# A change to a kernel

A Trainium2 kernel in raw Bass. Each change is traced through the code before it is run; then its result is given, and at the end why.

## The inputs

From the reference program:

~~~python
kernel_name = 'mk_conv_seq_d2_conv_nchw128_r2_e094ff'
~~~

The reference program's inputs, by name, type and shape:

~~~text
x: float32 [32, 64, 56, 56]
L0_conv_w1: float32 [64, 64, 3, 3]
L0_conv_gamma1: float32 [64]
L0_conv_beta1: float32 [64]
L0_conv_w2: float32 [64, 64, 3, 3]
L0_conv_gamma2: float32 [64]
L0_conv_beta2: float32 [64]
L1_conv_a: float32 [64]
L1_conv_b: float32 [64]
L1_conv_alpha_table: float32 [32, 8]
L1_conv_mix: float32 [64, 8]
L1_conv_id_gain: float32 [64]
L1_conv_bias: float32 [64]
~~~

## The kernel

This version passes the check below. Parts that the changes do not touch are left out, as marked.

~~~python
from contextlib import ExitStack
import concourse.bass as bass
from concourse import mybir
F32 = mybir.dt.float32
F16 = mybir.dt.float16
BF16 = mybir.dt.bfloat16
I32 = mybir.dt.int32
U16 = mybir.dt.uint16
ALU = mybir.AluOpType
ACT = mybir.ActivationFunctionType
AX = mybir.AxisListType
N, C, H, W = 32, 64, 56, 56
P = 2 * C
PAIRS = N // 2
PX = H * W
HP, WP = H + 2, W + 2
TAPS = 9
ROWS = 8
TILE = ROWS * W
TILES = H // ROWS
EARLY_TILES = 3
EARLY = EARLY_TILES * ROWS + 1
BANK = 512
EPS = 1e-5
SPLIT = 64.0
K = 32
R = 8
CHUNK = PX // 2
CHUNKS = 2 * PAIRS
SUB = CHUNK // 4
QUADS = 4
TABLES = 5
STEPS = 16
CENTRES = STEPS + 1
T_ABS, T_CUBE, T_SQ, T_LIN, T_VAL = range(TABLES)
SIGN_QUADS = (1, 2, 3)
VECTOR_QUADS = (0,)
GROUP = 32
BUFS = 4
SHIFT = 192.0
POINT = 2.0 ** 25
TOP = 33 * POINT - 128
WIDEN = 256.0
# ... lines 44 to 46 left out
def wait_past(eng, sem, count):
    if not isinstance(count, int) or count > 0:
        eng.wait_ge(sem, count)
def in_front(eng, value):
    number = value if not hasattr(value, "offset") else value.offset * 4
    if not isinstance(number, int):
        eng.to_reg(number)
    return value
def convolutions(nc, sem, keep, wts, par_dram, mix_t, alpha_t, x, y1, y2):
    with ExitStack() as ctx:
        def sb(name, shape, dt=F32):
            return ctx.enter_context(nc.sbuf_tensor(name, shape, dt))
        xin = [sb(f"xin{b}", [P, PX]) for b in range(2)]
        split = [[sb(f"split{b}{i}", [P, HP * WP], F16) for i in range(2)] for b in range(2)]
        yout = [sb(f"yout{b}", [P, PX]) for b in range(2)]
        stats = sb("stats", [P, PAIRS * TILES, 6])
        mv = sb("mv", [P, 2])
        mean2 = sb("mean2", [P, 2])
        tmp = sb("tmp", [P, 8])
# ... lines 66 to 68 left out
        row_scale = sb("row_scale", [P, 2])
        mix_sb = sb("mix_sb", [R, P])
        mix_by_group = sb("mix_by_group", [R, 2, P])
        alpha_sb = sb("alpha_sb", [R, K])
        ident4 = sb("ident4", [P, GROUP])
        ctl = sb("ctl", [P, 3, K + 4])
# ... lines 75 to 83 left out
        dhi16 = sb("dhi16", [P, 2, TABLES, QUADS], F16)
        dhi = sb("dhi", [P, 2, TABLES, QUADS])
        dlo = sb("dlo", [P, 2, TABLES, QUADS])
        acc = ctx.enter_context(nc.psum_tensor("acc", [P, TILES, BANK], F32))
        ps_small = ctx.enter_context(nc.psum_tensor("ps_small", [P, BANK], F32))
        par, cst, avg, thr = keep["par"], keep["cst"], keep["avg"], keep["thr"]
        w_loaded = [sem(f"w_loaded{n}") for n in range(2)]
        small_loaded = sem("small_loaded")
        loaded = [sem(f"x_loaded{b}") for b in range(2)]
        stored = [sem(f"y_stored{b}") for b in range(2)]
        early_loaded = sem("early_x_loaded")
        early_normed = sem("early_normed")
        early_hi = sem("early_hi_done")
        early_lo = sem("early_lo_done")
        w_chain = sem("w_chain")
        w_ready = sem("first_weights_ready")
        second_weights_ready = sem("second_weights_ready")
        pool_chain = sem("pool_chain")
        averaging_ready = sem("averaging_ready")
        table_ready = sem("table_ready")
        steps_ready = sem("steps_ready")
        chain = sem("table_chain")
        borders_clear = sem("borders_clear")
        normed = sem("normed")
        hi_done = sem("hi_done")
        lo_done = sem("lo_done")
        tile_done = sem("tile_done")
        evacuated = sem("evacuated")
        counted = sem("counted")
        tail = sem("bn_chain")
        stats_ready = sem("stats_ready")
        mean_ready = sem("mean_ready")
# ... lines 116 to 120 left out
        half_rounds = PAIRS // 2
        x_first = x[0]
        def inner(t, first, end):
            return t[:, :].rearrange("p (h w) -> p h w", h=HP)[:, 1 + first:1 + end, 1:W + 1]
        def rows(t, first, end):
            return t[:, :].rearrange("p (h w) -> p h w", h=H)[:, first:end, :]
        def pieces(g, conv):
            if isinstance(g, int) and g == conv * PAIRS:
                return ((True, 0, EARLY), (False, EARLY, H))
            return ((False, 0, H),)
        def rounds(eng, conv, body):
            first, last = conv * half_rounds, (conv + 1) * half_rounds - 1
            body(first, first)
            with eng.Fori(first + 1, last) as i:
                body(i, None)
            body(last, last)
        def is_last(n):
            return n in (half_rounds - 1, 2 * half_rounds - 1)
        @block.sync
        def _(sp):
            sp.dma_start(xin[0][:, 0:EARLY * W], x[0][:, 0:EARLY * W]).then_inc(early_loaded, 16)
            for half in range(2):
                sp.dma_start(raw[0][half * C:(half + 1) * C, :], wts[0]).then_inc(w_loaded[0], 16)
            sp.dma_start(xin[0][:, EARLY * W:PX], x[0][:, EARLY * W:PX]).then_inc(loaded[0], 16)
            sp.dma_start(xin[1][:, :], x[1]).then_inc(loaded[1], 16)
            for half in range(2):
                sp.dma_start(raw[1][half * C:(half + 1) * C, :], wts[1]).then_inc(w_loaded[1], 16)
                sp.dma_start(par[half * C:(half + 1) * C, :], par_dram).then_inc(small_loaded, 16)
                sp.dma_start(mix_sb[:, half * C:(half + 1) * C], mix_t).then_inc(small_loaded, 16)
                for g in range(4):
                    sp.dma_start(mix_by_group[:, half, g * GROUP:(g + 1) * GROUP],
                                 mix_t[:, half * GROUP:(half + 1) * GROUP]).then_inc(small_loaded, 16)
            sp.dma_start(alpha_sb[:, :], alpha_t).then_inc(small_loaded, 16)
            def body(i, n, src, dst, base):
                if n == 2 * half_rounds - 1:
                    sp.wait_ge(stored[0], 16 * (half_rounds + 1))
                    for half in range(2):
                        px = slice(half * CHUNK, (half + 1) * CHUNK)
                        sp.dma_start(keep["zbuf"][half][:, :], y2[0][:, px]).then_inc(keep["y_loaded"][half], 16)
                        sp.dma_start(keep["lin"][half][:, :], x_first[:, px]).then_inc(keep["x_loaded"][half], 16)
                for b in range(2):
                    g = 2 * i + b
                    if not is_last(n):
                        following = in_front(sp, src[g + 2 - base])
                        sp.wait_ge(lo_done, 2 * g + 2)
                        sp.dma_start(xin[b][:, :], following).then_inc(loaded[b], 16)
                    place = in_front(sp, dst[g - base])
                    sp.wait_ge(evacuated, 2 * g + 2)
                    sp.dma_start(place, yout[b][:, :]).then_inc(stored[b], 16)
                    if n == half_rounds - 1:
                        sp.wait_ge(lo_done, 2 * g + 2)
                        sp.wait_ge(stored[b], 16)
                        sp.dma_start(xin[b][:, :], y1[b]).then_inc(loaded[b], 16)
            rounds(sp, 0, lambda i, n: body(i, n, x, y1, 0))
            for b in range(2):
                sp.wait_ge(stored[b], 16 * half_rounds)
            rounds(sp, 1, lambda i, n: body(i, n, y1, y2, PAIRS))
            for b in range(2):
                sp.wait_ge(stored[b], 32 * half_rounds)
        @block.gpsimd
        def _(pool):
            done = [0]
            def link(ins):
                done[0] += 1
                ins.then_inc(pool_chain, 1)
                pool.wait_ge(pool_chain, done[0])
            link(pool.memset(avg[:, :], 0.0))
            for base in (0, -C, C):
                link(pool.affine_select(out=avg[:, :], in_=avg[:, :], compare_op=ALU.not_equal, fill=0.5,
                                        base=base, pattern=[[-1, P]], channel_multiplier=1))
            pool.memset(tmp[:, 7:8], 0.0).then_inc(averaging_ready, 1)
            link(pool.memset(ident4[:, :], 0.0))
            for g in range(4):
                link(pool.affine_select(out=ident4[:, :], in_=ident4[:, :], compare_op=ALU.not_equal, fill=1.0,
                                        base=-g * GROUP, pattern=[[-1, GROUP]], channel_multiplier=1))
            link(pool.memset(cst[:, CELL_B:CELL_B + 1], SHIFT - 0.5 + 2.0 ** -10))
            for q in range(QUADS):
                for g in range(4):
                    above = SHIFT + 1 + 2 * (4 * q + g)
                    link(pool.memset(thr[g * GROUP:(g + 1) * GROUP, q:q + 1],
                                     0.5 - above if q in SIGN_QUADS else above))
            pool.wait_ge(w_loaded[1], 32)
            link(pool.tensor_scalar(below[1][:, :], raw[1][:, :], 0.0, None, ALU.is_lt))
            link(pool.tensor_scalar(signs[1][:, :], raw[1][:, :], 0.0, None, ALU.is_gt))
            link(pool.tensor_tensor(signs[1][:, :], signs[1][:, :], below[1][:, :], ALU.subtract))
            pool.wait_ge(w_ready, 2)
            for part in range(2):
                pool.tensor_scalar(keep["w"][1][part][:, :], signs[1][:, :], row_scale[:, part:part + 1],
                                   None, ALU.mult).then_inc(second_weights_ready, 1)
            pool.wait_ge(steps_ready, 1)
            for t in range(TABLES):
                for half in range(2):
                    for q in range(QUADS):
                        for part, d in enumerate((dhi, dlo)):
                            link(pool.tensor_scalar(keep["diag"][part][:, half, t, q, :], ident4[:, :],
                                                    d[:, half, t, q:q + 1], None, ALU.mult))
        @block.scalar
        def _(act):
            def hi_parts(g, b, i, conv):
                if not (isinstance(g, int) and g < 2):
                    act.wait_ge(tile_done, TILES * (g - 1))
                for early, first, end in pieces(g, conv):
                    if early and conv == 0:
                        act.wait_ge(early_loaded, 16)
                    else:
                        act.wait_ge(loaded[b], 16 * i + 16)
                    if conv == 1:
                        act.activation(rows(xin[b], first, end), rows(xin[b], first, end), ACT.Relu,
                                       bias=cst[:, BN1_B:BN1_B + 1],
                                       scale=cst[:, BN1_S:BN1_S + 1]).then_inc(early_normed if early else normed, 1)
                        if early:
                            act.wait_ge(early_normed, 1)
                        else:
                            act.wait_ge(normed, g + 1 - PAIRS)
                    for img in range(2):
                        half = slice(img * C, (img + 1) * C)
                        act.activation(inner(split[b][img], first, end)[half], rows(xin[b], first, end)[half],
                                       ACT.Identity, scale=1.0 / SPLIT).then_inc(early_hi if early else hi_done, 1)
            def evacuate(g, b, i):
                wait_past(act, stored[b], 16 * i)
                wait_past(act, counted, TILES * (g - 1))
                for part, (lo, hi) in enumerate(((0, 4), (4, TILES))):
                    act.wait_ge(tile_done, TILES * g + hi)
                    act.activation(yout[b][:, lo * TILE:hi * TILE].rearrange("p (t x) -> p t x", x=TILE),
                                   acc[:, lo:hi, 0:TILE], ACT.Copy).then_inc(evacuated, 1)
            def convolve(conv):
                start = conv * half_rounds
                hi_parts(2 * start, 0, start, conv)
                def body(i, n):
                    hi_parts(2 * i + 1, 1, i, conv)
                    evacuate(2 * i, 0, i)
                    if not is_last(n):
                        hi_parts(2 * i + 2, 0, i + 1, conv)
                    evacuate(2 * i + 1, 1, i)
                rounds(act, conv, body)
                act.wait_ge(var_ready, conv + 1)
                act.activation(tmp[:, 2:3], tmp[:, 1:2], ACT.Sqrt).then_inc(root_ready, 1)
                act.wait_ge(bn_ready, conv + 1)
                if conv == 1:
                    act.wait_ge(spline_ready, 1)
            act.wait_ge(w_chain, 4)
            act.activation(tmp[:, 5:6], row_scale[:, 0:1], ACT.Identity)
            convolve(0)
            convolve(1)
        @block.vector
        def _(dve):
            count = {w_chain: 0, chain: 0, tail: 0}
            def link(ins, of):
                count[of] += 1
                ins.then_inc(of, 1)
                dve.wait_ge(of, count[of])
            for part in range(2):
                link(dve.memset(row_scale[part * C:(part + 1) * C, part:part + 1], SPLIT), w_chain)
                link(dve.memset(row_scale[part * C:(part + 1) * C, 1 - part:2 - part], 1.0), w_chain)
            for t in (*split[0], *split[1]):
                image = t[:, :].rearrange("p (h w) -> p h w", h=HP)
                dve.memset(image[:, 0:HP:HP - 1, :], 0.0).then_inc(borders_clear, 1)
                dve.memset(image[:, 1:H + 1, 0:WP:WP - 1], 0.0).then_inc(borders_clear, 1)
            dve.wait_ge(w_loaded[0], 32)
            link(dve.tensor_scalar(below[0][:, :], raw[0][:, :], 0.0, None, ALU.is_lt), w_chain)
            link(dve.scalar_tensor_tensor(out=signs[0][:, :], in0=raw[0][:, :], scalar=0.0, in1=below[0][:, :],
                                          op0=ALU.is_gt, op1=ALU.subtract), w_chain)
            for part in range(2):
                dve.tensor_scalar(keep["w"][0][part][:, :], signs[0][:, :], row_scale[:, part:part + 1],
                                  None, ALU.mult).then_inc(w_ready, 1)
            def lo_parts(g, b, conv):
                for early, first, end in pieces(g, conv):
                    for img in range(2):
                        if early:
                            dve.wait_ge(early_hi, 2 * conv + img + 1)
                        else:
                            dve.wait_ge(hi_done, 2 * g + img + 1)
                        half = slice(img * C, (img + 1) * C)
                        other = slice((1 - img) * C, (2 - img) * C)
                        dve.scalar_tensor_tensor(out=inner(split[b][img], first, end)[other],
                                                 in0=inner(split[b][img], first, end)[half], scalar=-SPLIT,
                                                 in1=rows(xin[b], first, end)[half], op0=ALU.mult,
                                                 op1=ALU.add).then_inc(early_lo if early else lo_done, 1)
            def take_stats(g, b, base):
                for t in range(TILES):
                    dve.wait_ge(evacuated, 2 * g + 1 + (t >= 4))
                    dve.bn_stats(stats[:, bass.ds(TILES * (g - base) + t, 1), :],
                                 yout[b][:, t * TILE:(t + 1) * TILE]).then_inc(counted, 1)
            def tables():
                def col(c):
                    return cst[:, c:c + 1]
                def odd(first):
                    return ctl[:, :, first:first + 2 * CENTRES - 1:2]
                dve.wait_ge(table_ready, 1)
                link(dve.tensor_copy(ctl[:, :, 2:K + 2], ps_small[:, 0:3 * K].rearrange("p (l k) -> p l k", l=3)),
                     chain)
                for to, at in ((0, 2), (1, 2), (K + 2, K + 1), (K + 3, K + 1)):
                    link(dve.tensor_copy(ctl[:, :, to:to + 1], ctl[:, :, at:at + 1]), chain)
                link(dve.tensor_reduce(amax[:, :], ctl[:, :, :], AX.X, ALU.max, apply_absolute_value=True), chain)
# ... lines 315 to 345 left out
                link(dve.tensor_tensor(keep["first"][:, :], coef[:, 0, :, 0], halves[:, :], ALU.add), chain)
# ... lines 347 to 365 left out
            def spline_constants():
                def col(c):
                    return cst[:, c:c + 1]
# ... lines 369 to 376 left out
                first = keep["first"][:, T_VAL:T_VAL + 1]
                dve.tensor_tensor(first, first, t, ALU.add).then_inc(spline_ready, 1)
                dve.wait_ge(spline_ready, 1)
            def norm(conv, s, gamma):
                dve.wait_ge(counted, (conv + 1) * PAIRS * TILES)
                dve.bn_aggr(mv[:, :], stats[:, :, :]).then_inc(stats_ready, 1)
                dve.wait_ge(mean_ready, conv + 1)
                link(dve.tensor_copy(mean2[:, :], ps_small[:, 128:130]), tail)
                link(dve.tensor_tensor(tmp[:, 0:1], mv[:, 0:1], mean2[:, 0:1], ALU.subtract), tail)
                link(dve.tensor_tensor(tmp[:, 0:1], tmp[:, 0:1], tmp[:, 0:1], ALU.mult), tail)
                link(dve.tensor_scalar(tmp[:, 0:1], tmp[:, 0:1], EPS, None, ALU.add), tail)
                dve.tensor_tensor(tmp[:, 1:2], tmp[:, 0:1], mean2[:, 1:2], ALU.add).then_inc(var_ready, 1)
                dve.wait_ge(root_ready, conv + 1)
                root, r, t = tmp[:, 2:3], tmp[:, 3:4], tmp[:, 4:5]
# ... lines 391 to 399 left out
            for conv, (s, gamma) in enumerate(((BN1_S, GAMMA1), (BN2_S, GAMMA2))):
                base = conv * PAIRS
                lo_parts(base, 0, conv)
                def body(i, n):
                    lo_parts(2 * i + 1, 1, conv)
                    take_stats(2 * i, 0, base)
                    if not is_last(n):
                        lo_parts(2 * i + 2, 0, conv)
                    take_stats(2 * i + 1, 1, base)
                    if n == 0:
                        tables()
                rounds(dve, conv, body)
                norm(conv, s, gamma)
            spline_constants()
        @block.tensor
        def _(pe):
            def conv_pair(g, b, weights, conv):
                apart = len(pieces(g, conv)) > 1
                if apart:
                    pe.wait_ge(early_lo, 2 * conv + 2)
                else:
                    pe.wait_ge(lo_done, 2 * g + 2)
                for t in range(TILES):
                    if apart and t == EARLY_TILES:
                        pe.wait_ge(lo_done, 2 * g + 2)
                    wait_past(pe, evacuated, 2 * (g - 1) + 1 + (t >= 4))
                    for tap in range(TAPS):
                        dy, dx = divmod(tap, 3)
                        for img in range(2):
                            src_rows = split[b][img][:, :].rearrange("p (h w) -> p h w", h=HP)
                            mm = pe.matmul(acc[img * C:(img + 1) * C, t, 0:TILE],
                                           weights[img][:, tap * C:(tap + 1) * C],
                                           src_rows[:, t * ROWS + dy:t * ROWS + dy + ROWS, dx:dx + W],
                                           start=(tap == 0), stop=(tap == TAPS - 1))
                    mm.then_inc(tile_done, 1)
            pe.wait_ge(w_ready, 2)
            pe.wait_ge(borders_clear, 8)
            for conv in range(2):
                def body(i, n):
                    for b in range(2):
                        conv_pair(2 * i + b, b, keep["w"][conv], conv)
                    if n == 0:
                        pe.wait_ge(small_loaded, 13 * 16)
                        for l, mix in enumerate((mix_sb[:, :], mix_by_group[:, 0, :], mix_by_group[:, 1, :])):
                            mm = pe.matmul(ps_small[:, l * K:(l + 1) * K], mix, alpha_sb[:, :], start=True, stop=True)
                        mm.then_inc(table_ready, 1)
                rounds(pe, conv, body)
                pe.wait_ge(stats_ready, conv + 1)
                if conv == 0:
                    pe.wait_ge(averaging_ready, 1)
                    pe.wait_ge(second_weights_ready, 2)
                pe.matmul(ps_small[:, 128:130], avg[:, :], mv[:, :], start=True, stop=True).then_inc(mean_ready, 1)
def spline(nc, sem, keep, y2, x, out):
    with ExitStack() as ctx:
        def sb(name, shape, dt=F32):
            return ctx.enter_context(nc.sbuf_tensor(name, shape, dt))
        place, lin = keep["zbuf"], keep["lin"]
# ... lines 457 to 462 left out
        tab = [ctx.enter_context(nc.psum_tensor(f"tab{s}", [P, 4, BANK], F32)) for s in range(2)]
        cst, par, thr, first = keep["cst"], keep["par"], keep["thr"], keep["first"]
        y_loaded, x_loaded = keep["y_loaded"], keep["x_loaded"]
        copied = [sem(f"cell_copied{b}") for b in range(2)]
        stored = [sem(f"out_stored{b}") for b in range(BUFS)]
# ... lines 468 to 476 left out
        table_ready = sem("table_summed")
# ... lines 478 to 483 left out
        def cc(c):
            return cst[:, c:c + 1]
        def quarters(t):
            return t[:, :].rearrange("p (q x) -> p q x", q=4)
        def summed(i, b, t):
            return tab[(b + t) % 2][:, :, 0:SUB]
        def rounds(eng, body):
            def four(i, n):
                for b in range(BUFS):
                    body(i, b, n)
            last = CHUNKS // BUFS - 1
            four(0, 0)
            with eng.Fori(1, last) as i:
                four(i, None)
            four(last, last)
        def exists(n, b):
            return n is None or 0 <= BUFS * n + b < CHUNKS
        @block.sync
        def _(sp):
            def part(t, i, b):
                return in_front(sp, t[2 * i + b // 2][:, (b % 2) * CHUNK:(b % 2 + 1) * CHUNK])
            def load(i, b):
                c = BUFS * i + b
                ysrc = part(y2, i, b)
                xsrc = part(x, i, b)
                before, free = in_front(sp, c - 1), in_front(sp, 16 * (i + b // BUFS))
                wait_past(sp, offset_ready, before)
                wait_past(sp, cell_ready, before)
                sp.dma_start(place[b % 2][:, :], ysrc).then_inc(y_loaded[b % 2], 16)
                wait_past(sp, stored[b % BUFS], free)
                sp.dma_start(lin[b % BUFS][:, :], xsrc).then_inc(x_loaded[b % BUFS], 16)
            def spread(i, b):
                c = BUFS * i + b
                made, used = in_front(sp, c + 1), in_front(sp, len(VECTOR_QUADS) * (c - 1))
                used_signs = in_front(sp, len(SIGN_QUADS) * (c - 1))
                sp.wait_ge(cell_ready, made)
                wait_past(sp, mask_ready, used)
                wait_past(sp, sign_mask_ready, used_signs)
                for g in range(4):
                    for j in range(4):
                        sp.dma_start(cell4[b % 2][g * GROUP:(g + 1) * GROUP, j, :],
                                     cell[b % 2][j * GROUP:(j + 1) * GROUP, :]).then_inc(copied[b % 2], 16)
            def store(i, b):
                dst = part(out, i, b)
                made = in_front(sp, BUFS * i + b + 1)
                sp.wait_ge(whole, made)
                sp.dma_start(dst, lin[b % BUFS][:, :]).then_inc(stored[b % BUFS], 16)
            spread(0, 0)
            load(0, 2)
            spread(0, 1)
            def body(i, b, n):
                if exists(n, b - 1):
                    store(i, b - 1)
                if exists(n, b + 3):
                    load(i, b + 3)
                if exists(n, b + 2):
                    spread(i, b + 2)
            rounds(sp, body)
            store(CHUNKS // BUFS - 1, BUFS - 1)
            for b in range(BUFS):
                sp.wait_ge(stored[b], 16 * (CHUNKS // BUFS))
        @block.scalar
        def _(act):
            def position(i, b):
                act.wait_ge(sum_ready, BUFS * i + b + 1)
                act.activation(place[b % 2][:, :], lin[b % BUFS][:, :], ACT.Identity, bias=cc(U_B),
                               scale=cc(U_S)).then_inc(place_ready, 1)
            def cells(i, b):
                act.wait_ge(fixed_ready, BUFS * i + b + 1)
                wait_past(act, copied[b % 2], 256 * (2 * i + b // 2))
                upper = place[b % 2][:, :].bitcast(U16)[:, 1:2 * CHUNK:2]
                act.activation(cell[b % 2][:, :], upper, ACT.Identity, bias=cc(CELL_B),
                               scale=2.0 ** -9).then_inc(cell_ready, 1)
            def sides(i, b):
                c = BUFS * i + b
                act.wait_ge(offset_ready, c + 1)
                wait_past(act, cubes_ready, c)
                act.activation(side[:, :], offset[b % 2][:, :], ACT.Abs, scale=1 / POINT).then_inc(side_ready, 1)
            def sign_mask(i, b, q):
                act.wait_ge(copied[b % 2], 256 * (2 * i + b // 2 + 1))
                wait_past(act, table_ready, TABLES * (BUFS * i + b - 1))
                act.activation(mask[b % 2][q][:, :, :], cell4[b % 2][:, :, :], ACT.Sign,
                               bias=thr[:, q:q + 1]).then_inc(sign_mask_ready, 1)
            position(0, 0)
            position(0, 1)
            cells(0, 0)
            sign_mask(0, 0, SIGN_QUADS[0])
            sign_mask(0, 0, SIGN_QUADS[1])
            cells(0, 1)
            sign_mask(0, 0, SIGN_QUADS[2])
            sides(0, 0)
            def body(i, b, n):
                following, after = exists(n, b + 1), exists(n, b + 2)
                if following:
                    sign_mask(i, b + 1, SIGN_QUADS[0])
                if after:
                    position(i, b + 2)
                if following:
                    sign_mask(i, b + 1, SIGN_QUADS[1])
                if after:
                    cells(i, b + 2)
                if following:
                    sign_mask(i, b + 1, SIGN_QUADS[2])
                    sides(i, b + 1)
            rounds(act, body)
        @block.vector
        def _(dve):
            def total(i, b):
                dve.wait_ge(y_loaded[b % 2], 16 * (2 * i + b // 2 + 1))
                dve.wait_ge(x_loaded[b % BUFS], 16 * (i + b // BUFS + 1))
                dve.scalar_tensor_tensor(out=lin[b % BUFS][:, :], in0=place[b % 2][:, :], scalar=cc(BN2_S),
                                         in1=lin[b % BUFS][:, :], op0=ALU.mult, op1=ALU.add).then_inc(sum_ready, 1)
            def fixed(i, b):
                dve.wait_ge(place_ready, BUFS * i + b + 1)
                dve.tensor_scalar(place[b % 2][:, :].bitcast(I32), place[b % 2][:, :], cc(U_LO), cc(U_HI), ALU.max,
                                  ALU.min).then_inc(fixed_ready, 1)
# ... lines 600 to 610 left out
            def masks(i, b):
                dve.wait_ge(copied[b % 2], 256 * (2 * i + b // 2 + 1))
                wait_past(dve, table_ready, TABLES * (BUFS * i + b - 1))
                for q in VECTOR_QUADS:
                    dve.tensor_scalar(mask[b % 2][q][:, :, :], cell4[b % 2][:, :, :], thr[:, q:q + 1], None,
                                      ALU.is_ge).then_inc(mask_ready, 1)
            def base(t):
                return first[:, t:t + 1]
            def used(i, b, t):
                return TABLES * (BUFS * i + b) + t + 1
            def side_product(i, b):
                dve.wait_ge(side_ready, BUFS * i + b + 1)
                dve.wait_ge(table_ready, used(i, b, T_ABS))
                dve.scalar_tensor_tensor(out=quarters(side), in0=summed(i, b, T_ABS), scalar=base(T_ABS),
                                         in1=quarters(side), op0=ALU.add, op1=ALU.mult).then_inc(table_used, 1)
            def cube_product(i, b):
                dve.wait_ge(offset_ready, BUFS * i + b + 1)
                wait_past(dve, whole, BUFS * i + b)
                dve.wait_ge(table_ready, used(i, b, T_CUBE))
                dve.scalar_tensor_tensor(out=quarters(poly), in0=summed(i, b, T_CUBE), scalar=base(T_CUBE),
                                         in1=quarters(offset[b % 2]), op0=ALU.add, op1=ALU.mult).then_inc(table_used, 1)
            def both_cubes(i, b):
                dve.wait_ge(table_used, used(i, b, T_CUBE))
                dve.scalar_tensor_tensor(out=poly[:, :], in0=poly[:, :], scalar=1 / POINT, in1=side[:, :],
                                         op0=ALU.mult, op1=ALU.add).then_inc(cubes_ready, 1)
            def add_table(i, b, t, made):
                dve.wait_ge(made, BUFS * i + b + 1)
                dve.wait_ge(table_ready, used(i, b, t))
                dve.scalar_tensor_tensor(out=quarters(poly), in0=summed(i, b, t), scalar=base(t),
                                         in1=quarters(poly), op0=ALU.add, op1=ALU.add).then_inc(table_used, 1)
            def times_offset(i, b, t, done):
                dve.wait_ge(table_used, used(i, b, t))
                dve.scalar_tensor_tensor(out=poly[:, :], in0=offset[b % 2][:, :], scalar=1 / POINT, in1=poly[:, :],
                                         op0=ALU.mult, op1=ALU.mult).then_inc(done, 1)
# ... lines 645 to 657 left out
            def body(i, b, n):
                previous, following, after = exists(n, b - 1), exists(n, b + 1), exists(n, b + 2)
                if previous:
                    add_table(i, b - 1, T_VAL, slope_ready)
                if after:
                    total(i, b + 2)
                if previous:
                    finish(i, b - 1)
                side_product(i, b)
                if after:
                    fixed(i, b + 2)
                    linear(i, b + 2)
                if following:
                    offsets(i, b + 1)
                cube_product(i, b)
                if following:
                    masks(i, b + 1)
                both_cubes(i, b)
                add_table(i, b, T_SQ, cubes_ready)
                times_offset(i, b, T_SQ, square_ready)
                add_table(i, b, T_LIN, square_ready)
                times_offset(i, b, T_LIN, slope_ready)
# ... lines 680 to 684 left out
        def _(pe):
            def table(i, b, t):
                c = BUFS * i + b
                wait_past(pe, table_used, TABLES * c + t - 1)
                for q in range(QUADS):
                    if t == 0 and q in SIGN_QUADS:
                        pe.wait_ge(sign_mask_ready, len(SIGN_QUADS) * c + SIGN_QUADS.index(q) + 1)
                    elif t == 0:
                        pe.wait_ge(mask_ready, len(VECTOR_QUADS) * c + VECTOR_QUADS.index(q) + 1)
                    for sub in range(4):
                        for part in range(2):
                            for j in range(4):
                                mm = pe.matmul(tab[(b + t) % 2][j * GROUP:(j + 1) * GROUP, sub, 0:SUB],
                                               keep["diag"][part][:, j % 2, t, q, :],
                                               mask[b % 2][q][:, j, sub * SUB:(sub + 1) * SUB],
                                               start=(q == 0 and part == 0),
                                               stop=(q == QUADS - 1 and part == 1))
                mm.then_inc(table_ready, 1)
            def body(i, b, n):
                for t in range(TABLES):
                    table(i, b, t)
            rounds(pe, body)
def build(nc, x, w1, w2, par_dram, mix_t, alpha_t, out):
    y1 = nc.dram_tensor("y1_scratch", (PAIRS, P, PX), F32).ap()
    y2 = nc.dram_tensor("y2_scratch", (PAIRS, P, PX), F32).ap()
    x_pairs = x.rearrange("(j a) c h w -> j (a c) (h w)", a=2)
    out_pairs = out.rearrange("(j a) c h w -> j (a c) (h w)", a=2)
    with ExitStack() as ctx:
        def sb(name, shape, dt=F32):
            return ctx.enter_context(nc.sbuf_tensor(name, shape, dt))
        def sem(name):
            return ctx.enter_context(nc.semaphore(name))
# ... lines 717 to 719 left out
            "avg": sb("avg", [P, P]),
            "thr": sb("thr", [P, QUADS]),
            "first": sb("first", [P, TABLES]),
# ... lines 723 to 731 left out
def kernel(x, L0_conv_w1, L0_conv_gamma1, L0_conv_beta1, L0_conv_w2, L0_conv_gamma2, L0_conv_beta2,
# ... lines 733 to 746 left out
    args = [nc.dram_tensor("in_" + name, a.shape, F32, kind="ExternalInput").ap() for name, a in arrays.items()]
    out = nc.dram_tensor("out", (N, C, H, W), F32, kind="ExternalOutput").ap()
# ... lines 749 to 752 left out
~~~

## The check

Each version is built for the chip and then run in the instruction-level simulator with its race detector on. The run must end, and the outputs must be finite and agree with the reference within bounds. A version can fail by a data race, a semaphore race, a deadlock, NaN or inf, wrong values, a read of memory that it has not written, or a refusal by the build. The simulator fills memory that was never written with NaN and refuses most reads of bytes that still belong to an earlier tile. The race detector takes semaphore waits and drains, with what follows from them, as order. Queue order serves between TensorE's matmuls and transposes, except in the row-tile case below; on another engine it does not order a compute instruction's write after an earlier compute instruction's read, whatever the distance. It also counts as data races, when nothing orders them, two engines on one PSUM bank and 32-partition quadrant, reads included; two matmuls from different row tiles of one tiling mode into one bank and quadrant; and two Pool instructions in which different Q7 cores both read or both write the same 16 partitions, the cores being counted from each operand's start partition. A wait on an engine's compute instruction covers its earlier compute instructions. Most reads of SBUF or PSUM bytes last written under another tensor's name are refused, padding included.

## Change 1, to the kernel above

~~~diff
--- before.py
+++ after.py
@@ -15,11 +15,15 @@
 PX = H * W
 HP, WP = H + 2, W + 2
 TAPS = 9
-ROWS = 8
+ROWS = 7
 TILE = ROWS * W
-TILES = H // ROWS
-EARLY_TILES = 3
-EARLY = EARLY_TILES * ROWS + 1
+TILES = 4
+BANDS = 2
+BAND = H // BANDS
+EARLY_TILES = 2
+EARLY_ROWS = ((0, 15), (27, 43))
+LATE_ROWS = ((15, 27), (43, H))
+COUNTS = 2 * TILES
 BANK = 512
 EPS = 1e-5
 SPLIT = 64.0
@@ -57,9 +61,9 @@
         def sb(name, shape, dt=F32):
             return ctx.enter_context(nc.sbuf_tensor(name, shape, dt))
         xin = [sb(f"xin{b}", [P, PX]) for b in range(2)]
-        split = [[sb(f"split{b}{i}", [P, HP * WP], F16) for i in range(2)] for b in range(2)]
+        split = [[sb(f"split{b}{part}", [P, HP * WP], F16) for part in range(2)] for b in range(2)]
         yout = [sb(f"yout{b}", [P, PX]) for b in range(2)]
-        stats = sb("stats", [P, PAIRS * TILES, 6])
+        stats = sb("stats", [P, PAIRS * COUNTS, 6])
         mv = sb("mv", [P, 2])
         mean2 = sb("mean2", [P, 2])
         tmp = sb("tmp", [P, 8])
@@ -84,14 +88,15 @@
         dhi16 = sb("dhi16", [P, 2, TABLES, QUADS], F16)
         dhi = sb("dhi", [P, 2, TABLES, QUADS])
         dlo = sb("dlo", [P, 2, TABLES, QUADS])
-        acc = ctx.enter_context(nc.psum_tensor("acc", [P, TILES, BANK], F32))
-        ps_small = ctx.enter_context(nc.psum_tensor("ps_small", [P, BANK], F32))
+        acc = ctx.enter_context(nc.psum_tensor("acc", [P, 2 * TILES, BANK], F32))
+        ps_small = acc[:, 2 * TILES - 1, TILE:BANK]
         par, cst, avg, thr = keep["par"], keep["cst"], keep["avg"], keep["thr"]
         w_loaded = [sem(f"w_loaded{n}") for n in range(2)]
         small_loaded = sem("small_loaded")
         loaded = [sem(f"x_loaded{b}") for b in range(2)]
         stored = [sem(f"y_stored{b}") for b in range(2)]
         early_loaded = sem("early_x_loaded")
+        late_loaded = sem("late_x_loaded")
         early_normed = sem("early_normed")
         early_hi = sem("early_hi_done")
         early_lo = sem("early_lo_done")
@@ -101,6 +106,7 @@
         pool_chain = sem("pool_chain")
         averaging_ready = sem("averaging_ready")
         table_ready = sem("table_ready")
+        table_copied = sem("table_copied")
         steps_ready = sem("steps_ready")
         chain = sem("table_chain")
         borders_clear = sem("borders_clear")
@@ -126,8 +132,14 @@
             return t[:, :].rearrange("p (h w) -> p h w", h=H)[:, first:end, :]
         def pieces(g, conv):
             if isinstance(g, int) and g == conv * PAIRS:
-                return ((True, 0, EARLY), (False, EARLY, H))
-            return ((False, 0, H),)
+                return [(True, first, end) for first, end in EARLY_ROWS] + [(False, first, end) for first, end in LATE_ROWS]
+            return [(False, 0, H)]
+        def parts_of(g, conv):
+            return len(pieces(g, conv)) // 2 or 1
+        def late(g, conv):
+            return g + 1 + (conv + 1)
+        def by_band(t):
+            return t[:, :].rearrange("p (r x) -> p r x", r=2)
         def rounds(eng, conv, body):
             first, last = conv * half_rounds, (conv + 1) * half_rounds - 1
             body(first, first)
@@ -138,10 +150,12 @@
             return n in (half_rounds - 1, 2 * half_rounds - 1)
         @block.sync
         def _(sp):
-            sp.dma_start(xin[0][:, 0:EARLY * W], x[0][:, 0:EARLY * W]).then_inc(early_loaded, 16)
+            for first, end in EARLY_ROWS:
+                sp.dma_start(xin[0][:, first * W:end * W], x[0][:, first * W:end * W]).then_inc(early_loaded, 16)
             for half in range(2):
                 sp.dma_start(raw[0][half * C:(half + 1) * C, :], wts[0]).then_inc(w_loaded[0], 16)
-            sp.dma_start(xin[0][:, EARLY * W:PX], x[0][:, EARLY * W:PX]).then_inc(loaded[0], 16)
+            for first, end in LATE_ROWS:
+                sp.dma_start(xin[0][:, first * W:end * W], x[0][:, first * W:end * W]).then_inc(late_loaded, 16)
             sp.dma_start(xin[1][:, :], x[1]).then_inc(loaded[1], 16)
             for half in range(2):
                 sp.dma_start(raw[1][half * C:(half + 1) * C, :], wts[1]).then_inc(w_loaded[1], 16)
@@ -151,9 +165,10 @@
                     sp.dma_start(mix_by_group[:, half, g * GROUP:(g + 1) * GROUP],
                                  mix_t[:, half * GROUP:(half + 1) * GROUP]).then_inc(small_loaded, 16)
             sp.dma_start(alpha_sb[:, :], alpha_t).then_inc(small_loaded, 16)
-            def body(i, n, src, dst, base):
+            def body(i, n, src, dst, conv):
+                base = conv * PAIRS
                 if n == 2 * half_rounds - 1:
-                    sp.wait_ge(stored[0], 16 * (half_rounds + 1))
+                    sp.wait_ge(stored[0], 32 * (half_rounds + 1))
                     for half in range(2):
                         px = slice(half * CHUNK, (half + 1) * CHUNK)
                         sp.dma_start(keep["zbuf"][half][:, :], y2[0][:, px]).then_inc(keep["y_loaded"][half], 16)
@@ -162,21 +177,25 @@
                     g = 2 * i + b
                     if not is_last(n):
                         following = in_front(sp, src[g + 2 - base])
-                        sp.wait_ge(lo_done, 2 * g + 2)
+                        used = in_front(sp, late(g, conv))
+                        sp.wait_ge(lo_done, used)
                         sp.dma_start(xin[b][:, :], following).then_inc(loaded[b], 16)
-                    place = in_front(sp, dst[g - base])
-                    sp.wait_ge(evacuated, 2 * g + 2)
-                    sp.dma_start(place, yout[b][:, :]).then_inc(stored[b], 16)
+                    place = dst[g - base].rearrange("(a c) (h x) -> h c a x", a=2, h=BANDS)
+                    places = [in_front(sp, place[band]) for band in range(BANDS)]
+                    done = in_front(sp, 2 * g + 2)
+                    sp.wait_ge(evacuated, done)
+                    for band in range(BANDS):
+                        sp.dma_start(places[band], by_band(yout[b])[band * C:(band + 1) * C]).then_inc(stored[b], 16)
                     if n == half_rounds - 1:
-                        sp.wait_ge(lo_done, 2 * g + 2)
-                        sp.wait_ge(stored[b], 16)
+                        sp.wait_ge(lo_done, late(g, conv))
+                        sp.wait_ge(stored[b], 32)
                         sp.dma_start(xin[b][:, :], y1[b]).then_inc(loaded[b], 16)
             rounds(sp, 0, lambda i, n: body(i, n, x, y1, 0))
             for b in range(2):
-                sp.wait_ge(stored[b], 16 * half_rounds)
-            rounds(sp, 1, lambda i, n: body(i, n, y1, y2, PAIRS))
+                sp.wait_ge(stored[b], 32 * half_rounds)
+            rounds(sp, 1, lambda i, n: body(i, n, y1, y2, 1))
             for b in range(2):
-                sp.wait_ge(stored[b], 32 * half_rounds)
+                sp.wait_ge(stored[b], 64 * half_rounds)
         @block.gpsimd
         def _(pool):
             done = [0]
@@ -203,7 +222,6 @@
             link(pool.tensor_scalar(below[1][:, :], raw[1][:, :], 0.0, None, ALU.is_lt))
             link(pool.tensor_scalar(signs[1][:, :], raw[1][:, :], 0.0, None, ALU.is_gt))
             link(pool.tensor_tensor(signs[1][:, :], signs[1][:, :], below[1][:, :], ALU.subtract))
-            pool.wait_ge(w_ready, 2)
             for part in range(2):
                 pool.tensor_scalar(keep["w"][1][part][:, :], signs[1][:, :], row_scale[:, part:part + 1],
                                    None, ALU.mult).then_inc(second_weights_ready, 1)
@@ -221,28 +239,31 @@
                     act.wait_ge(tile_done, TILES * (g - 1))
                 for early, first, end in pieces(g, conv):
                     if early and conv == 0:
-                        act.wait_ge(early_loaded, 16)
+                        act.wait_ge(early_loaded, 32)
+                    elif isinstance(g, int) and g == 0:
+                        act.wait_ge(late_loaded, 32)
                     else:
-                        act.wait_ge(loaded[b], 16 * i + 16)
+                        act.wait_ge(loaded[b], 16 * i + 16 * b)
                     if conv == 1:
                         act.activation(rows(xin[b], first, end), rows(xin[b], first, end), ACT.Relu,
                                        bias=cst[:, BN1_B:BN1_B + 1],
                                        scale=cst[:, BN1_S:BN1_S + 1]).then_inc(early_normed if early else normed, 1)
                         if early:
-                            act.wait_ge(early_normed, 1)
+                            act.wait_ge(early_normed, 1 + EARLY_ROWS.index((first, end)))
+                        elif (first, end) in LATE_ROWS:
+                            act.wait_ge(normed, 1 + LATE_ROWS.index((first, end)))
                         else:
-                            act.wait_ge(normed, g + 1 - PAIRS)
-                    for img in range(2):
-                        half = slice(img * C, (img + 1) * C)
-                        act.activation(inner(split[b][img], first, end)[half], rows(xin[b], first, end)[half],
-                                       ACT.Identity, scale=1.0 / SPLIT).then_inc(early_hi if early else hi_done, 1)
+                            act.wait_ge(normed, g + 2 - PAIRS)
+                    act.activation(inner(split[b][0], first, end), rows(xin[b], first, end),
+                                   ACT.Identity, scale=1.0 / SPLIT).then_inc(early_hi if early else hi_done, 1)
             def evacuate(g, b, i):
-                wait_past(act, stored[b], 16 * i)
-                wait_past(act, counted, TILES * (g - 1))
-                for part, (lo, hi) in enumerate(((0, 4), (4, TILES))):
-                    act.wait_ge(tile_done, TILES * g + hi)
-                    act.activation(yout[b][:, lo * TILE:hi * TILE].rearrange("p (t x) -> p t x", x=TILE),
-                                   acc[:, lo:hi, 0:TILE], ACT.Copy).then_inc(evacuated, 1)
+                wait_past(act, stored[b], 32 * i)
+                wait_past(act, counted, COUNTS * (g - 1))
+                for part in range(2):
+                    act.wait_ge(tile_done, TILES * g + 2 * part + 2)
+                    act.activation(yout[b][:, :].rearrange("p (r k x) -> p k r x", r=2, k=TILES)[:, 2 * part:2 * part + 2],
+                                   acc[:, 4 * part:4 * part + 4, 0:TILE].rearrange("p (k r) x -> p k r x", r=2),
+                                   ACT.Copy).then_inc(evacuated, 1)
             def convolve(conv):
                 start = conv * half_rounds
                 hi_parts(2 * start, 0, start, conv)
@@ -258,7 +279,7 @@
                 act.wait_ge(bn_ready, conv + 1)
                 if conv == 1:
                     act.wait_ge(spline_ready, 1)
-            act.wait_ge(w_chain, 4)
+            act.wait_ge(w_chain, 1)
             act.activation(tmp[:, 5:6], row_scale[:, 0:1], ACT.Identity)
             convolve(0)
             convolve(1)
@@ -269,9 +290,8 @@
                 count[of] += 1
                 ins.then_inc(of, 1)
                 dve.wait_ge(of, count[of])
-            for part in range(2):
-                link(dve.memset(row_scale[part * C:(part + 1) * C, part:part + 1], SPLIT), w_chain)
-                link(dve.memset(row_scale[part * C:(part + 1) * C, 1 - part:2 - part], 1.0), w_chain)
+            for part, scale in enumerate((SPLIT, 1.0)):
+                link(dve.memset(row_scale[:, part:part + 1], scale), w_chain)
             for t in (*split[0], *split[1]):
                 image = t[:, :].rearrange("p (h w) -> p h w", h=HP)
                 dve.memset(image[:, 0:HP:HP - 1, :], 0.0).then_inc(borders_clear, 1)
@@ -285,30 +305,31 @@
                                   None, ALU.mult).then_inc(w_ready, 1)
             def lo_parts(g, b, conv):
                 for early, first, end in pieces(g, conv):
-                    for img in range(2):
-                        if early:
-                            dve.wait_ge(early_hi, 2 * conv + img + 1)
-                        else:
-                            dve.wait_ge(hi_done, 2 * g + img + 1)
-                        half = slice(img * C, (img + 1) * C)
-                        other = slice((1 - img) * C, (2 - img) * C)
-                        dve.scalar_tensor_tensor(out=inner(split[b][img], first, end)[other],
-                                                 in0=inner(split[b][img], first, end)[half], scalar=-SPLIT,
-                                                 in1=rows(xin[b], first, end)[half], op0=ALU.mult,
-                                                 op1=ALU.add).then_inc(early_lo if early else lo_done, 1)
+                    if early:
+                        dve.wait_ge(early_hi, 2 * conv + 1 + EARLY_ROWS.index((first, end)))
+                    elif (first, end) in LATE_ROWS:
+                        dve.wait_ge(hi_done, late(g, conv) - 1 + LATE_ROWS.index((first, end)))
+                    else:
+                        dve.wait_ge(hi_done, late(g, conv))
+                    dve.scalar_tensor_tensor(out=inner(split[b][1], first, end), in0=inner(split[b][0], first, end),
+                                             scalar=-SPLIT, in1=rows(xin[b], first, end), op0=ALU.mult,
+                                             op1=ALU.add).then_inc(early_lo if early else lo_done, 1)
             def take_stats(g, b, base):
-                for t in range(TILES):
-                    dve.wait_ge(evacuated, 2 * g + 1 + (t >= 4))
-                    dve.bn_stats(stats[:, bass.ds(TILES * (g - base) + t, 1), :],
-                                 yout[b][:, t * TILE:(t + 1) * TILE]).then_inc(counted, 1)
+                for t in range(COUNTS):
+                    part, r, k = t // 4, t // 2 % 2, t // 4 * 2 + t % 2
+                    dve.wait_ge(evacuated, 2 * g + 1 + part)
+                    own = slice((r * TILES + k) * TILE, (r * TILES + k + 1) * TILE)
+                    dve.bn_stats(stats[:, bass.ds(COUNTS * (g - base) + t, 1), :], yout[b][:, own]).then_inc(counted, 1)
+            def copy_table():
+                dve.wait_ge(table_ready, 1)
+                dve.tensor_copy(ctl[:, :, 2:K + 2],
+                                ps_small[:, 0:3 * K].rearrange("p (l k) -> p l k", l=3)).then_inc(table_copied, 1)
             def tables():
                 def col(c):
                     return cst[:, c:c + 1]
                 def odd(first):
                     return ctl[:, :, first:first + 2 * CENTRES - 1:2]
-                dve.wait_ge(table_ready, 1)
-                link(dve.tensor_copy(ctl[:, :, 2:K + 2], ps_small[:, 0:3 * K].rearrange("p (l k) -> p l k", l=3)),
-                     chain)
+                dve.wait_ge(table_copied, 1)
                 for to, at in ((0, 2), (1, 2), (K + 2, K + 1), (K + 3, K + 1)):
                     link(dve.tensor_copy(ctl[:, :, to:to + 1], ctl[:, :, at:at + 1]), chain)
                 link(dve.tensor_reduce(amax[:, :], ctl[:, :, :], AX.X, ALU.max, apply_absolute_value=True), chain)
@@ -378,10 +399,10 @@
                 dve.tensor_tensor(first, first, t, ALU.add).then_inc(spline_ready, 1)
                 dve.wait_ge(spline_ready, 1)
             def norm(conv, s, gamma):
-                dve.wait_ge(counted, (conv + 1) * PAIRS * TILES)
+                dve.wait_ge(counted, (conv + 1) * PAIRS * COUNTS)
                 dve.bn_aggr(mv[:, :], stats[:, :, :]).then_inc(stats_ready, 1)
                 dve.wait_ge(mean_ready, conv + 1)
-                link(dve.tensor_copy(mean2[:, :], ps_small[:, 128:130]), tail)
+                link(dve.tensor_copy(mean2[:, :], ps_small[:, 96:98]), tail)
                 link(dve.tensor_tensor(tmp[:, 0:1], mv[:, 0:1], mean2[:, 0:1], ALU.subtract), tail)
                 link(dve.tensor_tensor(tmp[:, 0:1], tmp[:, 0:1], tmp[:, 0:1], ALU.mult), tail)
                 link(dve.tensor_scalar(tmp[:, 0:1], tmp[:, 0:1], EPS, None, ALU.add), tail)
@@ -403,6 +424,8 @@
                 def body(i, n):
                     lo_parts(2 * i + 1, 1, conv)
                     take_stats(2 * i, 0, base)
+                    if n == 0:
+                        copy_table()
                     if not is_last(n):
                         lo_parts(2 * i + 2, 0, conv)
                     take_stats(2 * i + 1, 1, base)
@@ -413,24 +436,42 @@
             spline_constants()
         @block.tensor
         def _(pe):
+            def spline_tables():
+                pe.wait_ge(small_loaded, 13 * 16)
+                pe.wait_ge(evacuated, 2)
+                for l, mix in enumerate((mix_sb[:, :], mix_by_group[:, 0, :], mix_by_group[:, 1, :])):
+                    mm = pe.matmul(ps_small[:, l * K:(l + 1) * K], mix, alpha_sb[:, :], start=True, stop=True)
+                mm.then_inc(table_ready, 1)
             def conv_pair(g, b, weights, conv):
                 apart = len(pieces(g, conv)) > 1
                 if apart:
                     pe.wait_ge(early_lo, 2 * conv + 2)
                 else:
-                    pe.wait_ge(lo_done, 2 * g + 2)
-                for t in range(TILES):
-                    if apart and t == EARLY_TILES:
-                        pe.wait_ge(lo_done, 2 * g + 2)
-                    wait_past(pe, evacuated, 2 * (g - 1) + 1 + (t >= 4))
+                    pe.wait_ge(lo_done, late(g, conv))
+                with_tables = isinstance(g, int) and g == 1
+                free = in_front(pe, 2 * (g - 1) + 1)
+                for k in range(TILES):
+                    if apart and k == EARLY_TILES:
+                        pe.wait_ge(lo_done, late(g, conv))
+                    if with_tables and k == 1:
+                        spline_tables()
+                    if with_tables and k == TILES - 1:
+                        pe.wait_ge(table_copied, 1)
+                    wait_past(pe, evacuated, free)
+                    free = in_front(pe, 2 * (g - 1) + 1 + (k >= 1))
                     for tap in range(TAPS):
                         dy, dx = divmod(tap, 3)
-                        for img in range(2):
-                            src_rows = split[b][img][:, :].rearrange("p (h w) -> p h w", h=HP)
-                            mm = pe.matmul(acc[img * C:(img + 1) * C, t, 0:TILE],
-                                           weights[img][:, tap * C:(tap + 1) * C],
-                                           src_rows[:, t * ROWS + dy:t * ROWS + dy + ROWS, dx:dx + W],
-                                           start=(tap == 0), stop=(tap == TAPS - 1))
+                        for part in range(2):
+                            image = split[b][part][:, :].rearrange("p (h w) -> p h w", h=HP)
+                            for r in range(2):
+                                own = slice(r * C, (r + 1) * C)
+                                for band in range(BANDS):
+                                    first = band * BAND + k * ROWS + dy
+                                    mm = pe.matmul(acc[band * C:(band + 1) * C, 2 * k + r, 0:TILE],
+                                                   weights[part][own, tap * C:(tap + 1) * C],
+                                                   image[own, first:first + ROWS, dx:dx + W],
+                                                   start=(tap == 0 and part == 0),
+                                                   stop=(tap == TAPS - 1 and part == 1))
                     mm.then_inc(tile_done, 1)
             pe.wait_ge(w_ready, 2)
             pe.wait_ge(borders_clear, 8)
@@ -438,17 +479,12 @@
                 def body(i, n):
                     for b in range(2):
                         conv_pair(2 * i + b, b, keep["w"][conv], conv)
-                    if n == 0:
-                        pe.wait_ge(small_loaded, 13 * 16)
-                        for l, mix in enumerate((mix_sb[:, :], mix_by_group[:, 0, :], mix_by_group[:, 1, :])):
-                            mm = pe.matmul(ps_small[:, l * K:(l + 1) * K], mix, alpha_sb[:, :], start=True, stop=True)
-                        mm.then_inc(table_ready, 1)
                 rounds(pe, conv, body)
                 pe.wait_ge(stats_ready, conv + 1)
                 if conv == 0:
                     pe.wait_ge(averaging_ready, 1)
                     pe.wait_ge(second_weights_ready, 2)
-                pe.matmul(ps_small[:, 128:130], avg[:, :], mv[:, :], start=True, stop=True).then_inc(mean_ready, 1)
+                pe.matmul(ps_small[:, 96:98], avg[:, :], mv[:, :], start=True, stop=True).then_inc(mean_ready, 1)
 def spline(nc, sem, keep, y2, x, out):
     with ExitStack() as ctx:
         def sb(name, shape, dt=F32):
~~~

### Trace

**Step 1. The hunks, in order.**
- Constants: ROWS=7, TILE=392, TILES=4, two bands of 28 rows, early rows (0,15) and (27,43), late rows (15,27) and (43,56), COUNTS=8.
- `split[b][part]`: now hi/lo for both images. `stats` becomes [P,128,6].
- PSUM: `acc` takes 8 banks, `ps_small` becomes columns 392..511 of bank 7.
- Semaphores: `late_loaded`, `table_copied` added.
- Helpers: `pieces`, `parts_of`, `late`, `by_band`.
- Sync: early and late loads in two DMAs each, two stores per pair, `stored` thresholds doubled, `late(g, conv)` for `lo_done`.
- Pool: `pool.wait_ge(w_ready, 2)` removed.
- Scalar: new load waits, one hi activation per piece, new evacuation pattern, `w_chain` wait 4 becomes 1.
- Vector: `row_scale` memsets by column, new `lo_parts`, `take_stats`, `copy_table`, mean columns 96:98.
- Tensor: 64-row tiles per image, column tile per band, tables moved into pair 1.

**Step 2. Geometry.** Do early rows cover tiles k=0,1? Band 0 outputs rows 0..13 and needs inputs up to 14: (0,15). Band 1 outputs 28..41 and needs 27..42: (27,43). Covered. 2·4·392 = 3136 = PX.

**Step 3. `late`.** It gives g+conv+2. `lo_done` after g=0 is 2 (two late pieces), after g=1 is 3, after g=15 is 17. Pair 16 adds 2: 19 = late(16,1). Pair 17: 20. `hi_done` counts alike; late pieces wait for 1, 2 and 18, 19. `early_hi` waits 1, 2, then 3, 4. `normed` waits 1, 2, then 3 for g=17 (`g + 2 - PAIRS`). All agree.

**Step 4. `loaded`.** The wait is `16 * i + 16 * b`. Pair 0 uses `late_loaded` at 32. Pair 2 (i=1, b=0) waits 16, the first increment of `loaded[0]`. Pair 1 waits 16. Pair 16 (i=8): seven x loads plus `y1[0]` give 128. Pair 17: 144, that is nine loads. Agree.

**Step 5. `stored`.** Each round adds 32. Evacuation waits `32 * i`, so a later round's store cannot help meet an earlier threshold. `stored[b] >= 32` therefore names round 0's two DMAs, which cover both bands of `y1[b]`. y2[0] is the ninth round: 32·9. The ends are 256 and 512. The destination view [c, a, x] matches yout's partition band·64+c with image r.

**Step 6. Evacuation.** Source banks are 4·part..4·part+3, viewed (k r), bank 2k+r. The target has k then r, x=392, so shapes are [128,2,2,392] on both sides. `tile_done` waits 4g+2 and 4g+4. On the tensor side k=0,1 wait 2(g-1)+1 and k=2,3 wait 2(g-1)+2, through the `free` value carried over. No bank is written while ACT reads it.

**Step 7. Row tiles.** Do two row tiles meet in a bank? Image r sits on partitions 64r and writes bank 2k+r only. Bands take different quadrants. Each bank and quadrant sees one `start` (tap 0, part 0), then additions. The Trainium skill's PSUM page says the zero region is bank × written quadrants, so one band's start does not clear the other's bits.

**Step 8. `ps_small` in bank 7.** `spline_tables` waits `evacuated >= 2`, so pair 0's tile 3 is complete and read. The vector copy increments `table_copied`, and the tensor queue waits for it before k=3 of pair 1. ACT reads bank 7 for pair 1 only after `tile_done` 8. The averaging matmul waits `stats_ready`, which follows all evacuations. Conv 1 begins after `early_lo` 4, which the vector engine issues after `norm` has copied the mean. Columns 0:98 fit in 120. Does `copy_table` deadlock? It needs pair 1's lo parts, issued before it, pair 0's evacuation and 13 small loads. None depends on it. `tables` is partly left out; its first wait is printed.

**Step 9. Statistics.** `counted` gains 8 per pair, and the waits are 8(g-1) and 128(conv+1). Slices use (r·4+k)·392, with k=0,1 in part 0. Each partition now holds one band over both images; averaging c and c+64 still gives equal-weight halves. Closed.

**Step 10. Weights.** `row_scale` column 0 is 64 and column 1 is 1.0 on all partitions, matching hi = x/64 and lo = x − 64·hi. The scalar engine reads column 0 after `w_chain >= 1`, which is exactly the first linked memset: `for part, scale in enumerate((SPLIT, 1.0))`. Closed.

**Step 11. The removed Pool wait.** Pool still runs `pool.tensor_scalar(keep["w"][1][part][:, :], signs[1][:, :], row_scale[:, part:part + 1], ...)`. Who writes `row_scale`? The vector engine: `link(dve.memset(row_scale[:, part:part + 1], scale), w_chain)`. What orders Pool after it? Before the change, `w_ready` 2 came from vector instructions after the `w_chain` waits. Now the Pool block waits before this read only on `pool_chain` (its own) and `w_loaded[1]` 32. The DMAs behind `w_loaded[1]` are issued by sync with no preceding wait on anything from the vector engine. `pool_chain` is incremented only by Pool. No path leads from the memsets to the Pool read.

The Trainium skill's overview says the engines have separate instruction streams and synchronise only through semaphores. Timing probably lets the memsets land long before, since they are the vector queue's first instructions and the load comes late, so the values would come out right. The detector counts waits, not timing. Both columns are affected, on all partitions.

**Step 12. Remaining places.** `signs[1]` and `below[1]` are chained within Pool. The tensor engine waits `second_weights_ready` 2 before conv 1, too late to order the Pool read. `stats` grows by 384 bytes, small. Operand shapes for activation, `bn_stats` (392 columns) and matmul (N=392, start partitions 0/64) are legal.

**Step 13. Weighing.** Counts, bank ownership and arithmetic close. One fault remains: `row_scale`, written by the vector engine and read by Pool with no order on any schedule, because the only wait joining them was deleted. The forecast is a data race in SBUF.

Verdict before the run: it fails with a data race (chance of passing: 5 in 100).

### Result

The version failed with a data race.

~~~text
RaceCondition: Single-core race (core 0)
READ(row_scale) without proper synchronization with prior op WRITE(row_scale) which is DVE instruction #1, but this READ is only synchronized with DVE instructions through #0.
Prior Instruction I-709 : DVE Memset out=[dt.float32@row_scale_set:[[2, 128], [1, 1]]] mode=Const constant=1115684864  update:S[w_chain]++1
Current Instruction I-319 :  PL TensorScalarPtr wait:S[pool_chain]>=29 out=[dt.float16@w1_0_set:[[576, 128], [1, 576]]] in=[dt.float32@w_signs1_set:[[576, 128], [1, 576]], dt.float32@row_scale_set:[[2, 128], [1, 1]]] op0=AluOpType.mult reverse0=False op1=AluOpType.bypass reverse1=False apply_transpose=False is_tensor_scalar_addr=False is_scalar_tensor_tensor=False is_tensor_tensor_scan=False negate_second_output=False  update:S[second_weights_ready]++1
~~~

## Trying a fix

Step 11 found this fault. The message's `READ(row_scale)` is Pool's I-319, waiting on `pool_chain` 29, and the write is vector memset I-709 (1115684864 is 64.0, column 0). A cross-engine wait supplies the missing order; `w_ready` 2 follows both memsets.

~~~diff
--- before.py
+++ after.py
@@ -223,4 +223,5 @@
             link(pool.tensor_scalar(signs[1][:, :], raw[1][:, :], 0.0, None, ALU.is_gt))
             link(pool.tensor_tensor(signs[1][:, :], signs[1][:, :], below[1][:, :], ALU.subtract))
+            pool.wait_ge(w_ready, 2)
             for part in range(2):
                 pool.tensor_scalar(keep["w"][1][part][:, :], signs[1][:, :], row_scale[:, part:part + 1],
~~~

Both `row_scale` memsets are linked before the vector products that raise `w_ready` to exactly 2, so Pool's reads become ordered after them. Those products need only `w_loaded[0]` and vector work, so no cycle arises. No space or count changes. The scalar engine's read of column 0 is already covered by `w_chain` 1. The remaining risk is a second fault in the new bank 7 sharing or the DMA counts, which recount cleanly. Chance of passing: 88 in 100.

The patched version passed the check.

The pass confirms that `pool.wait_ge(w_ready, 2)` closes the reported race and shows no second fault in the simulator; the patched version was not run on a chip. It cures, with more order than needed: Pool also waits for `w_loaded[0]`, the border memsets and the first weights. `pool.wait_ge(w_chain, 2)` at the same place would cover both memsets. The restored line gives up the removal of that wait; the rest of the change stays.

## Why change 1 failed

The rule is in the Trainium skill's overview: engines order one another only through semaphores. Before the change, `pool.wait_ge(w_ready, 2)` protected the read, because the vector engine raises `w_ready` only after the linked `row_scale` memsets.

On a chip nothing enforces the order either. The memsets head the vector queue while Pool works through 29 links and a load, so a stale read looks unlikely; that is not run.

The trace in hindsight. Step 11 decided it, and it holds. Recounted: `late` gives 2, 3, 17, 19, 20; `loaded` 128 and 144; `stored` 256, 288, 512; `stats` grows 96·4 = 384 bytes. Step 11 says both columns are affected; the message names only the first, and the second follows from the code. The patched version keeps the band layout, the shared bank 7 and the new counts, and its pass supports steps 2 to 10 for the simulator only. Steps 8 and 9 touch `tables` and `norm`, partly left out, though the waits they use are printed.

To carry over. When a change deletes a semaphore wait between engines, list every tensor the following instructions read or write. For each read, find a remaining path of waits back to any earlier write by another engine; for each write, find one back to any earlier read or write by another engine; and in PSUM, for each read or write, find one back to any earlier access by another engine to the same bank and quadrant, reads included. A wait that guarded one tensor by name may also have been the only order for a small constant such as `row_scale`.
